# A change to a kernel

A Trainium2 kernel in raw Bass. Each change is traced through the code before it is run; then its result is given, and at the end why.

## The inputs

From the reference program:

~~~python
kernel_name = 'mk_gnn_resnorm_d4_gnn_r64_4beec7'
~~~

The reference program's inputs, by name, type and shape:

~~~text
x: float32 [100000, 64]
src: int32 [50000]
dst: int32 [50000]
edge_attr_32: float32 [50000, 32]
L0_gnn_ws0: float32 [64, 128]
L0_gnn_wn0: float32 [64, 128]
L0_gnn_b0: float32 [128]
L0_gnn_ws1: float32 [128, 128]
L0_gnn_wn1: float32 [128, 128]
L0_gnn_b1: float32 [128]
L0_gnn_ws2: float32 [128, 64]
L0_gnn_wn2: float32 [128, 64]
L0_gnn_b2: float32 [64]
L1_gnn_W1: float32 [64, 64]
L1_gnn_b1: float32 [64]
L1_gnn_W2: float32 [64, 64]
L1_gnn_b2: float32 [64]
L2_gnn_W1: float32 [64, 64]
L2_gnn_b1: float32 [64]
L2_gnn_W2: float32 [64, 64]
L2_gnn_b2: float32 [64]
L3_gnn_mW1: float32 [160, 128]
L3_gnn_mb1: float32 [128]
L3_gnn_mW2: float32 [128, 64]
L3_gnn_mb2: float32 [64]
L3_gnn_uW1: float32 [128, 128]
L3_gnn_ub1: float32 [128]
L3_gnn_uW2: float32 [128, 64]
L3_gnn_ub2: float32 [64]
~~~

## The kernel

This version passes the check below. Parts that the changes do not touch are left out, as marked.

~~~python
# ... lines 1 to 7 stand in the diff
P = 128
NT = 16
BN = P * NT
GT = 8
ET = 8
HT = 4
D = 64
# ... lines 15 to 20 left out
class Sizes:
    def __init__(self, nodes, edges):
        self.nodes, self.edges = nodes, edges
        self.nb = -(-nodes // BN) + 1
        self.nb += self.nb % 2
        self.tiles = self.nb * NT
        self.etiles = self.nb * ET
        assert self.etiles * P >= edges
        self.ix_columns = -(-self.etiles // IX) * IX
        self.rows = self.nb * BN
        assert nodes < self.rows - BN
        self.pad_node = (self.nb - 1) * BN
        self.wide = -(-(self.tiles + NT) // P) * P
def build(nc, z, a, out):
    ctx = ExitStack()
    NB = z.nb
    def sb(name, shape, dt=F32):
        return ctx.enter_context(nc.sbuf_tensor(name, shape, dt))
    def dram(name, shape, dt=F32):
        return nc.dram_tensor(name, shape, dt).ap()
# ... lines 41 to 44 left out
    def kept(name):
        return f"{name}_{current[0]}" if name[0:2] == "g_" else name
    def S(name):
        if name in POOL_DMAS:
            key = kept(name)
            if key not in soft:
                soft[key] = ctx.enter_context(nc.semaphore(key))
            return soft[key]
        if name not in names:
            names[name] = sets[current[0]][len(names)]
        return names[name]
    def since(name):
        return base.get(kept(name), 0) if name in POOL_DMAS else first[0]
    def carry(name, count):
        base[kept(name)] = since(name) + count
# ... lines 60 to 67 left out
    def now(uses):
        return uses + (1 + first[0])
    def before(uses):
        return uses + first[0]
    def landed(name, uses, dmas=1):
        return uses * (16 * dmas) + (16 * dmas + since(name))
    s1_t, n1_t = dram("s1_t", [z.rows, H]), dram("n1_t", [z.rows, H])
    s2_t, n2_t = dram("s2_t", [z.rows, D]), dram("n2_t", [z.rows, D])
    x1_t, y1_t, y2_t = (dram(n, [z.rows, D]) for n in ("x1_t", "y1_t", "y2_t"))
# ... lines 77 to 82 stand in the diff
    def block_of(table, m, width):
        return table[bass.ds(m * BN, BN), :].rearrange("(p j) f -> p (j f)", p=P)
    src_ix = sb("src_ix", [P, z.ix_columns], I32)
    dst_ix = sb("dst_ix", [P, z.ix_columns], I32)
    dst_f = sb("dst_f", [P, z.etiles])
    window = sb("window", [P, 2, z.wide])
    slots = sb("slots", [1, 2, z.tiles], I32)
    flag = sb("flag", [1, 4], I32)
    deg = sb("deg", [P, z.tiles])
    invdeg = sb("invdeg", [P, z.tiles])
    dis = sb("dis", [P, z.tiles])
    ident = sb("ident", [P, P])
    iota = sb("iota", [P, P])
    eps_c = sb("eps_c", [P, 1])
    w0 = sb("w0", [P, H])
    w1 = sb("w1", [P, 2 * H])
    w2 = sb("w2", [P, H])
    wg1, wg2, wi1, wi2 = (sb(n, [P, P]) for n in ("wg1", "wg2", "wi1", "wi2"))
    wm1 = sb("wm1", [P, H])
    wm1e = sb("wm1e", [P, H])
    wm2 = sb("wm2", [P, P])
    wu1, wu2 = sb("wu1", [P, H]), sb("wu2", [P, P])
    b0c, bg1c, bi1c, bm1c, bu1c = (sb(n, [P, 1]) for n in ("b0c", "bg1c", "bi1c", "bm1c", "bu1c"))
    b1r, b2r, bg2r, bi2r, bm2r, bu2r = (
        sb(n, [P, w]) for n, w in (("b1r", H), ("b2r", D), ("bg2r", D), ("bi2r", D), ("bm2r", D), ("bu2r", D)))
    ps_all = ctx.enter_context(nc.psum_tensor("ps_all", [P, 8 * 512], F32))
    ps = [ps_all[:, 512 * i:512 * (i + 1)] for i in range(8)]
    def work(name, bytes_):
        return sb(name, [P, bytes_ // 4])
    HOT = 2 * 2 * GT * P
    RING_D, RING_H = RING * (D + 1), RING * H
    arena = sb("arena", [P, RING_D + 2 * HOT])
    ring = arena[:, 0:RING_H]
    load_a = [work(f"load_a{u}", NT * H * 4) for u in range(2)]
    load_b = [work(f"load_b{u}", NT * D * 4) for u in range(2)]
    store_a = [work(f"store_a{u}", NT * H * 4) for u in range(2)]
    store_b = [work(f"store_b{u}", NT * H * 4) for u in range(2)]
    tmp = [[work(f"tmp{k}{q}", 2048) for q in range(2)] for k in range(2)]
# ... lines 121 to 126 stand in the diff
    def setup():
        pro = ExitStack()
        def tb(name, shape, dt=F32):
            return pro.enter_context(nc.sbuf_tensor(name, shape, dt))
        E = z.etiles
        ring_i = ring[:, :].bitcast(I32)
        used = [0]
        def part(n, dt=I32):
# ... lines 135 to 137 left out
            return v if dt == I32 else v.bitcast(dt)
# ... lines 139 to 148 left out
        sc_i = tb("sc_i", [32, 6, 32], I32)
        viol = tb("viol", [P, 4])
        kw = tb("kw", [P, z.wide // P], I32)
        kw2 = tb("kw2", [P, z.wide // P], I32)
        tid = tb("tid", [P, z.wide // P])
        win_g = tb("win_g", [P, 2, 2, P], I32)
        win_f = tb("win_f", [P, 2, 2, P])
        iota_i = tb("iota_i", [P, P], I32)
        tid_i = tb("tid_i", [P, z.wide // P], I32)
        zero_i = tb("zero_i", [1, 2 * NT], I32)
        steps = E // CH
        NW = z.wide // P
        with nc.Block() as block:
            n_loads = [0]
            @block.sync
            def _(sp):
# ... lines 165 to 199 left out
                NR = z.tiles - NT
                sp.dma_start(win_d[NT:z.tiles], pref_d[0, 0:NR]).then_inc(S("tabs2"), 16)
                sp.dma_start(win_d[0:NT].rearrange("(o n) -> o n", o=1), zero_i[:, 0:NT]).then_inc(S("tabs2"), 16)
                for k in range(2):
                    sp.dma_start(slot_d[k, NT:z.tiles], pref_d[1 + k, 0:NR]).then_inc(S("tabs2"), 16)
                    sp.dma_start(slot_d[k:k + 1, 0:NT], zero_i[:, 0:NT]).then_inc(S("tabs2"), 16)
                left = z.wide - z.tiles
                for at in range(0, left, NT):
                    n = min(NT, left - at)
                    sp.dma_start(win_d[z.tiles + at:z.tiles + at + n].rearrange("(o n) -> o n", o=1), zero_i[:, 0:n]).then_inc(S("tabs2"), 16)
                sp.wait_ge(S("tabs2"), 16 * (6 + len(range(0, left, NT))))
# ... lines 211 to 217 left out
            def _(pool):
# ... lines 219 to 232 left out
                for c in range(NW):
                    if c >= 2:
                        pool.wait_ge(S("winf"), c - 1)
                    for k, ix in enumerate((kw, kw2)):
                        pool.indirect_dma_start(
                            out=win_g[:, c % 2, k, :], out_offset=None, in_=a["dst_rows"],
                            in_offset=bass.IndirectOffsetOnAxis(ap=ix[:, c:c + 1], axis=0)).then_inc(S(f"wing{c % 2}"), 16)
            @block.vector
            def _(ve):
# ... lines 242 to 262 left out
                step(V.tensor_scalar(tid[:, :], tid[:, :], float(-P), float(P * NT), ALU.mult, ALU.add))
# ... lines 264 to 308 left out
                step(V.tensor_scalar(sc[:, CC, :], sc[:, 11, :], float(z.tiles - NT), None, ALU.is_lt))
# ... lines 310 to 355 left out
    g_mask = sb("g_mask", [P, P])
    g_dst = sb("g_dst", [P, P], I32)
    g_small = sb("g_small", [P, 4])
    g_ix = sb("g_ix", [P, 3], I32)
    BIG = 1 << 22
    class General:
        def __init__(self, sums, width, table=None, direct=None):
            self.sums, self.width, self.table, self.direct = sums, width, table, direct
        def sync(self, sp):
            W = self.width
            sp.wait_ge(S("g_zero"), now(0))
            with sp.Fori(0, z.nb) as m:
                sp.dma_start(block_of(self.sums, m, W), store_a[0][:, 0:NT * W]).then_inc(S("g_cleared"), 16)
            def tile(m, t):
                k = m * ET + t
                sp.wait_ge(S("g_same"), before(k))
                sp.dma_start(g_dst[:, :], a["dst_rows"][bass.ds(k, 1), :].rearrange("o e -> (o e)").partition_broadcast(P)).then_inc(S("g_dst"), 16)
                if self.direct is not None:
                    sp.wait_ge(S("g_sum"), before(k))
                    block = self.direct[bass.ds(m * ET * P, ET * P), :].rearrange("(p t) f -> p t f", t=ET)
                    sp.dma_start(g_rows[:, 0:W], block[:, t, :]).then_inc(S("g_direct"), 16)
            with sp.Fori(0, NB) as m:
                for t in range(ET):
                    tile(m, t)
        def gpsimd(self, pool):
# ... lines 381 to 385 left out
            pool.wait_ge(S("g_cleared"), before(16 * z.nb))
            with pool.Fori(0, z.etiles) as k:
                pool.wait_ge(S("g_ix"), now(k))
                gate(pool)
                if self.table is not None:
                    pool.wait_ge(S("g_sum"), before(k))
                    gate(pool)
                    pool.indirect_dma_start(out=g_rows[:, 0:W], out_offset=None, in_=self.table,
                                            in_offset=bass.IndirectOffsetOnAxis(ap=g_ix[:, 0:1], axis=0)).then_inc(S("g_rows"), 16)
                pool.indirect_dma_start(out=g_old[:, 0:W], out_offset=None, in_=self.sums,
                                        in_offset=bass.IndirectOffsetOnAxis(ap=g_ix[:, 1:2], axis=0)).then_inc(S("g_old"), 16)
                pool.wait_ge(S("g_new"), now(k))
                gate(pool)
                pool.indirect_dma_start(out=self.sums, out_offset=bass.IndirectOffsetOnAxis(ap=g_ix[:, 2:3], axis=0),
                                        in_=g_new[:, 0:W], in_offset=None, bounds_check=z.rows - 1,
                                        oob_is_err=False).then_inc(S("g_put"), 16)
                pool.wait_ge(S("g_put"), landed("g_put", k))
                pool.sem_inc(S("g_stored"), 1)
            pool.sem_inc(S("g_all"), 1)
        def vector(self, ve):
            W = self.width
            V = nc.vector
            V.memset(store_a[0][:, 0:NT * W], 0.0).then_inc(S("g_zero"), 1)
# ... lines 409 to 411 left out
            with ve.Fori(0, z.etiles) as k:
# ... lines 413 to 420 left out
                V.tensor_scalar(g_same[:, :], g_dst[:, :], dst_f[:, bass.ds(k, 1)], None, ALU.is_equal).then_inc(S("g_same"), 1)
# ... lines 422 to 424 left out
                step(V.tensor_scalar(g_small[:, 1:2], dst_ix[:, bass.ds(k, 1)], 0.0, None, ALU.add))
                step(V.scalar_tensor_tensor(g_small[:, 2:3], g_small[:, 0:1], float(BIG), g_small[:, 1:2], ALU.mult, ALU.add))
                step(V.tensor_scalar(g_ix[:, 0:1], src_ix[:, bass.ds(k, 1)], 0.0, None, ALU.add))
                step(V.tensor_scalar(g_ix[:, 1:2], dst_ix[:, bass.ds(k, 1)], 0.0, None, ALU.add))
                V.tensor_copy(g_ix[:, 2:3], g_small[:, 2:3]).then_inc(S("g_ix"), 1)
                ve.wait_ge(S("g_sum"), now(k))
                ve.wait_ge(S("g_old"), landed("g_old", k))
                V.tensor_tensor(g_new[:, 0:W], ps[0][:, 0:W], g_old[:, 0:W], ALU.add).then_inc(S("g_new"), 1)
        def tensor(self, pe):
# ... lines 434 to 436 left out
            with pe.Fori(0, z.etiles) as k:
                pe.wait_ge(S("g_same"), now(k))
                pe.wait_ge(S("g_new"), before(k))
                if self.table is not None or self.direct is not None:
                    pe.wait_ge(S("g_rows" if self.direct is None else "g_direct"), landed("g_rows" if self.direct is None else "g_direct", k))
                pe.matmul(ps[0][:, 0:W], g_same[:, :], g_rows[:, 0:W], start=True, stop=True).then_inc(S("g_sum"), 1)
    def pass_over(p):
        if p.table is not None:
            for u in range(2):
                carry(f"rows{u}", 16 * ET * (NB // 2))
# ... lines 447 to 455 left out
    TURN = 4
    def bodies(eng, body, by=2, behind=2):
        n = (NB - behind) // by
        with eng.Fori(0, n) as it:
            for v in range(by):
                body(it * by + v, it * (by // 2) + v // 2, v % 2)
        for m in range(n * by, NB):
            body(m, m // 2, m % 2)
    def exists(m):
        return not isinstance(m, int) or m < NB
    def exists_before(m):
        return not isinstance(m, int) or m > 0
# ... lines 468 to 475 left out
    def gather_pool(pool, table, W, pitch, last_sum):
        def block(m, v, i, c):
            if v % 4 == 0:
                pool.wait_ge(S("ix"), landed("ix", c))
            if not isinstance(m, int) or m >= 2:
                pool.wait_ge(S(f"rows{v % 2}"), landed(f"rows{v % 2}", i - 1, ET))
            if not isinstance(m, int) or m >= RB:
                pool.wait_ge(S(last_sum), before(m - 5))
            gate(pool)
            for t in range(ET):
                at = v * ET + t
                pool.indirect_dma_start(
                    out=slot_rows(at, W, pitch), out_offset=None, in_=table,
                    in_offset=bass.IndirectOffsetOnAxis(ap=ix_now[:, at:at + 1], axis=0)).then_inc(S(f"rows{v % 2}"), 16)
        for m in range(min(RB, NB)):
            block(m, m, m // 2, m // 4)
        n = max(NB - RB, 0) // RB
# ... lines 493 to 496 left out
        for m in range((n + 1) * RB, NB):
            block(m, m % RB, m // 2, m // 4)
    def hot_matrices(at, q):
        return arena[:, at:at + HOT].rearrange("p (q k j n) -> p q k j n", q=2, k=2, j=GT)[:, q]
    def one_hots(ve, m, q, at):
        V = nc.vector
        V.tensor_tensor(hot_matrices(at, q),
# ... lines 504 to 509 stand in the diff
            return ap.rearrange("p (o w) -> p o w", o=1).to_broadcast([P, 2, W])
        places = [nc.values_load_multi_w_load_instructions(
            slots[0:1, k, bass.ds(m * NT + first, n)], engines=(mybir.EngineType.PE,), min_val=0, max_val=RING - 1,
            skip_runtime_bounds_check_because="the table holds remainders by RING")[1] for k in range(2)]
        for j in tiles:
            for k in range(2):
                rows = ring[:, bass.ds(places[k][j - first] * W, W)]
                wide = W == D and j % GT < GT - 1
                last = pe.matmul(out(j, 2) if wide else out(j, 1), hot_matrices(at, j // GT)[:, k, j % GT, :],
                                 both(rows) if wide else rows, start=(k == 0), stop=(k == 1))
        return last
    def group(ap, q, W=D):
        return ap[:, q * GT * W:(q + 1) * GT * W]
    def tiles3(ap, W=D):
        return ap.rearrange("p (j w) -> p j w", w=W)
    def per_node(table, m, q):
        return table[:, bass.ds(m * NT + q * GT, GT)].unsqueeze(2).to_broadcast([P, GT, D])
    def row(b, W=D, n=GT):
        return b[:, :].unsqueeze(1).to_broadcast([P, n, W])
    def general_sums(u, W):
        return ring[:, u * NT * H:u * NT * H + NT * W]
    def norm_center(ve, m, pre, act_groups=()):
# ... lines 532 to 540 left out
        for q in range(2):
            if q not in act_groups:
                ve.wait_ge(S(f"nm{q}"), now(m))
                V.tensor_tensor(tiles3(tmp[0][q][:, :]), tiles3(pre(q)),
                                stat[:, q, 1, :].unsqueeze(2).to_broadcast([P, GT, D]), ALU.add).then_inc(S(f"xc{q}"), 1)
    def norm_square(act, m, q, pre, by_act=False, adds=False):
        A = nc.scalar
        if by_act:
            act.wait_ge(S(f"nm{q}"), now(m))
            for j in range(GT):
                last = A.activation(store_a[1][:, (NT + q * GT + j) * D:(NT + q * GT + j + 1) * D], pre(q)[:, j * D:(j + 1) * D], ACT.Square,
                                    bias=stat[:, q, 1, j:j + 1], accum_out=stat[:, q, 2, j:j + 1])
            last.then_inc(S(f"vs{q}"), 1)
        elif adds:
            act.wait_ge(S(f"xc{q}"), now(m))
            act.wait_ge(S(f"sd{q}"), before(m))
            for j in range(GT):
# ... lines 558 to 568 left out
    def norm_apply(act, m, q, pre, to):
        act.wait_ge(S(f"shift{q}"), now(m))
        for j in range(GT):
# ... lines 572 to 574 left out
    def norm_var(ve, m, act_groups=()):
# ... lines 576 to 579 left out
    def norm_out(ve, m, to, act_groups=()):
# ... lines 581 to 586 left out
        for q in range(2):
# ... lines 588 to 590 left out
            else:
                V.tensor_tensor(tiles3(group(to, q)), tiles3(tmp[0][q][:, :]),
                                stat[:, q, 4, :].unsqueeze(2).to_broadcast([P, GT, D]), ALU.mult).then_inc(S(f"out{q}"), 1)
# ... lines 594 to 598 left out
    class Pass:
# ... lines 600 to 607 left out
        def load_block(self, sp, m, u):
            for table, buf, W in self.loads:
                sp.dma_start(buf[u][:, 0:NT * W], block_of(table, m, W)).then_inc(S(f"in{u}"), 16)
        def load_sums(self, sp, m, u):
            sp.dma_start(general_sums(u, self.W), block_of(self.gen.sums, m, self.W)).then_inc(S(f"sums{u}"), 16)
        def load_index(self, sp, c):
            sp.dma_start(ix_now[:, bass.ds((c % 2) * IX, IX)], src_ix[:, bass.ds(c * IX, IX)]).then_inc(S("ix"), 16)
        def sync_rows_first(self, sp):
            self.load_index(sp, 0)
        def sync_rows(self, sp, m, i, u, v):
            if v % 4 == 0 and exists(m + 4):
                c = m // 4 if isinstance(m, int) else self.chunk
                if not isinstance(m, int) or m > 0:
                    sp.wait_ge(S(self.last_sum), before(m))
                sp.wait_ge(S("ix"), landed("ix", c))
                self.load_index(sp, c + 1)
        def sync_loop(self, sp, windows):
            if windows:
                self.sync_rows_first(sp)
            for u in range(2):
# ... lines 628 to 633 stand in the diff
                    self.sync_rows(sp, m, i, u, v)
                if exists(m + 2):
                    for name in self.consumed:
                        sp.wait_ge(S(name), now(m))
                    self.load_block(sp, m + 2, u)
                    if not windows:
                        self.load_sums(sp, m + 2, u)
                for table, buf, W, signals in self.stores:
# ... lines 642 to 647 stand in the diff
                for v in range(4):
                    body(it * 4 + v, it * 2 + v // 2, v % 2, v)
            for m in range(n * 4, NB):
# ... lines 651 to 656 stand in the diff
            eng.wait_ge(S(f"put{u}"), before(i * 16 * len(self.stores)))
        def sums_here(self, ve, m, i, u, q, windows):
            if windows:
                ve.wait_ge(S(f"agg{q}"), now(m))
                return ps[q][:, 0:GT * D]
            ve.wait_ge(S(f"sums{u}"), landed(f"sums{u}", i))
            return group(general_sums(u, D), q)
        def rows_in(self, pe, i, u):
            pe.wait_ge(S(f"rows{u}"), landed(f"rows{u}", i, ET))
        def collect(self, pe, m, i, u, q):
            if not exists(m):
                return
            if q == 0:
                self.rows_in(pe, i, u)
            pe.wait_ge(S(f"hot{q}"), now(m))
            pe.wait_ge(S(f"mean{q}"), before(m))
            sums(pe, m, range(q * GT, q * GT + GT), lambda j, n: ps[q][:, (j % GT) * D:(j % GT + n) * D],
                 D, self.hot_at(u)).then_inc(S(f"agg{q}"), 1)
# ... lines 675 to 682 stand in the diff
                one_hots(ve, m, q, self.hot_at(u))
# ... lines 684 to 689 stand in the diff
            for q in range(2):
                self.hot_ahead(ve, m, u, q, windows)
        def take(self, ve, m, i, u, q, windows):
            pass
        def take_block(self, ve, m, i, u, windows):
            for q in range(2):
                self.take(ve, m, i, u, q, windows)
        def vector_loop(self, ve, windows):
            for m in range(self.ahead - 1):
                self.hots(ve, m, m, windows)
            self.take_block(ve, 0, 0, 0, windows)
            self.hots(ve, self.ahead - 1, (self.ahead - 1) % 2, windows)
            bodies(ve, lambda m, i, u: self.vector(ve, m, i, u, windows), by=TURN if windows else 2)
        def scalar_loop(self, act, windows):
            bodies(act, lambda m, i, u: self.scalar(act, m, i, u, windows), by=TURN if windows else 2)
        def front(self, pe, m, i, u, windows):
            pass
        def tensor_loop(self, pe, windows):
            if windows:
                for q in range(2):
                    self.collect(pe, 0, 0, 0, q)
            self.front(pe, 0, 0, 0, windows)
            bodies(pe, lambda m, i, u: self.tensor(pe, m, i, u, windows), by=TURN if windows else 2)
        def gpsimd_windows(self, pool):
            gather_pool(pool, self.table, self.W, self.pitch, self.last_sum)
        def emit(self):
            self.other = next_pass(self.number)
            with nc.Block() as block:
                @block.sync
                def _(sp):
                    def general():
                        self.gen.sync(sp)
                        sp.wait_ge(S("g_all"), now(0))
                        self.sync_loop(sp, False)
                    both_ways(sp, general, lambda: self.sync_loop(sp, True))
# ... lines 725 to 743 left out
    def pair_transposes(pe, src, bank):
        for r in range(GT // 2):
            last = pe.transpose(bank[:, r * P:(r + 1) * P], src[:, r * P:(r + 1) * P], ident[:, :])
        return last
    def pair_products(pe, lhs, w, bank):
        for r in range(GT // 2):
            last = pe.matmul(bank[:, r * P:(r + 1) * P], lhs[:, r * P:(r + 1) * P], w[:, :], start=True, stop=True)
        return last
    class Sage2(Pass):
# ... lines 753 to 755 left out
        def take_block(self, ve, m, i, u, windows):
            V = nc.vector
            if not exists(m):
# ... lines 759 to 770 left out
            norm_center(ve, m, pre_of)
        def vector(self, ve, m, i, u, windows):
            V = nc.vector
            self.stored(ve, i, u)
            norm_out(ve, m, store_a[u])
            self.take_block(ve, *later(m, i, u), windows)
            self.hots_ahead(ve, m, u, windows)
# ... lines 778 to 786 stand in the diff
            for q in range(2):
                act.wait_ge(S(f"tr{q}"), now(m))
                act.wait_ge(S(f"mm{q}"), before(m))
                nc.scalar.activation(tp[q][:, :], ps[2 + q], ACT.Copy).then_inc(S(f"ev{q}"), 1)
# ... lines 791 to 796 stand in the diff
                    self.collect(pe, *later(m, i, u), q)
        def tensor(self, pe, m, i, u, windows):
            for q in range(2):
                pe.wait_ge(S(f"out{q}"), now(m))
                pe.wait_ge(S(f"ev{q}"), before(m))
                pair_transposes(pe, group(store_a[u], q), ps[2 + q]).then_inc(S(f"tr{q}"), 1)
            for q in range(2):
# ... lines 804 to 807 left out
    class Gcn1(Pass):
# ... lines 809 to 811 left out
        def take_block(self, ve, m, i, u, windows):
            V = nc.vector
            if not exists(m):
# ... lines 815 to 828 left out
            self.stored(ve, i, u)
            for q in range(2):
                ve.wait_ge(S(f"mm{q}"), now(m))
                V.tensor_tensor(tiles3(group(store_b[u], q)), tiles3(ps[4 + q]), per_node(dis, m, q), ALU.mult).then_inc(S(f"y{q}"), 1)
        def scalar(self, act, m, i, u, windows):
            for q in range(2):
# ... lines 835 to 840 stand in the diff
            if windows:
                self.collect(pe, *later(m, i, u), 0)
            for q in range(2):
                pe.wait_ge(S(f"pre{q}"), now(m))
                pe.wait_ge(S(f"ev{q}"), before(m))
                pair_transposes(pe, tmp[1][q], ps[2 + q]).then_inc(S(f"tr{q}"), 1)
# ... lines 847 to 854 left out
    class Gcn2(Pass):
# ... lines 856 to 860 left out
        def take_block(self, ve, m, i, u, windows):
            V = nc.vector
            if not exists(m):
# ... lines 864 to 882 left out
        def vector(self, ve, m, i, u, windows):
            self.take_block(ve, *later(m, i, u), windows)
            if not exists(m + 1):
                norm_out(ve, m, None, (0, 1))
            self.hots_ahead(ve, m, u, windows)
        def scalar_loop(self, act, windows):
            for q in range(2):
                norm_square(act, 0, q, self.pre(0), True)
            super().scalar_loop(act, windows)
        def scalar(self, act, m, i, u, windows):
            norm_root(act, m)
            self.stored(act, i, u)
            for q in range(2):
                norm_apply(act, m, q, self.pre(u), store_a[u])
            if exists(m + 1):
                for q in range(2):
                    norm_square(act, m + 1, q, self.pre(1 - u), True)
# ... lines 900 to 908 left out
    class Gin(Pass):
# ... lines 910 to 912 left out
        def take(self, ve, m, i, u, q, windows):
            if not exists(m):
# ... lines 915 to 918 left out
            nc.vector.tensor_tensor(load_a[q][:, 0:GT * D], agg, group(load_b[u], q), ALU.add).then_inc(S(f"mean{q}"), 1)
# ... lines 920 to 935 left out
        def first_layer(self, act, m):
            if not exists(m):
                return
            for q in range(2):
                act.wait_ge(S(f"tr{q}"), now(m))
                act.wait_ge(S(f"hid{q}"), before(m))
                nc.scalar.activation(tp[q][:, :], ps[2 + q], ACT.Copy).then_inc(S(f"ev{q}"), 1)
            for q in range(2):
# ... lines 944 to 951 stand in the diff
                act.wait_ge(S(f"sum{q}"), now(m))
                nc.scalar.activation(tmp[1][q][:, :], tmp[0][q][:, :], ACT.Relu).then_inc(S(f"last{q}"), 1)
            for q in range(2):
# ... lines 955 to 960 stand in the diff
                pe.wait_ge(S(f"ev{q}"), before(m))
                pair_transposes(pe, load_a[q], ps[2 + q]).then_inc(S(f"tr{q}"), 1)
            for q in range(2):
                pe.wait_ge(S(f"ev{q}"), now(m))
                pe.wait_ge(S(f"relu{q}"), before(m))
                pe.matmul(ps[4 + q], wi1[:, :], tp[q][:, :], start=True, stop=True).then_inc(S(f"hid{q}"), 1)
# ... lines 967 to 982 left out
    class Chunks(Pass):
        last_sum = "agg3"
        hot_used = ("agg1", "agg3")
        def collect_chunk(self, pe, m, i, u, c):
            if not exists(m):
# ... lines 988 to 990 left out
            if c % 2 == 0:
                pe.wait_ge(S(f"hot{c // 2}"), now(m))
            pe.wait_ge(S(f"mean{c}"), before(m))
            W = self.pitch
            sums(pe, m, range(c * CT, c * CT + CT), lambda j, n: ps[c][:, (j % CT) * W:(j % CT + n) * W],
                 W, self.hot_at(u)).then_inc(S(f"agg{c}"), 1)
# ... lines 997 to 999 left out
    class Sage0(Chunks):
# ... lines 1001 to 1005 left out
        def load_block(self, sp, m, u):
            sp.dma_start(load_a[u][0:D, :], a["x_cols"][:, bass.ds(m * BN, BN)]).then_inc(S(f"in{u}"), 16)
        def take(self, ve, m, i, u, q, windows):
            if not exists(m):
                return
            V = nc.vector
            for c in (2 * q, 2 * q + 1):
                cols = lambda t: t[:, bass.ds(m * NT + c * CT, CT)]
# ... lines 1014 to 1019 left out
                else:
                    ve.wait_ge(S(f"sums{u}"), landed(f"sums{u}", i))
# ... lines 1022 to 1029 left out
        def vector_loop(self, ve, windows):
# ... lines 1031 to 1035 left out
            super().vector_loop(ve, windows)
# ... lines 1037 to 1040 left out
                V.tensor_tensor(tiles3(store_a[u][:, c * 512:(c + 1) * 512], H), tiles3(ps[7], H), row(b1r, H, CT), ALU.add).then_inc(S(f"s1{c}"), 1)
            self.stored(ve, i, u)
            for q in range(2):
                own(2 * q)
                self.hot_ahead(ve, m, u, q, windows)
                own(2 * q + 1)
                self.take(ve, *later(m, i, u), q, windows)
# ... lines 1048 to 1053 stand in the diff
            def evacuate(c):
                act.wait_ge(S(f"tr{c}"), now(m))
                A.activation(load_a[u][D:P, c * 512:(c + 1) * 512], ps[4][D:P, :], ACT.Copy).then_inc(S(f"ev{c}"), 1)
            def hidden(c):
                act.wait_ge(S(f"hid{c}"), now(m))
                act.wait_ge(S(f"nmm{(c + 2) % 4}"), now(m) if c >= 2 else before(m))
                A.activation(tp[c % 2][:, :], ps[5], ACT.Relu, bias=b0c[:, :]).then_inc(S(f"rel{c}"), 1)
            def neighbours(c):
                act.wait_ge(S(f"nmm{c}"), now(m))
                A.activation(store_b[u][:, c * 512:(c + 1) * 512], ps[6], ACT.Copy).then_inc(S(f"n1{c}"), 1)
            evacuate(0)
            for c in range(4):
                if c < 3:
                    evacuate(c + 1)
# ... lines 1068 to 1073 stand in the diff
                pe.wait_ge(S(f"{name}{(c + 3) % 4}"), now(m) if c else before(m))
            pe.wait_ge(S(f"rel{c}"), now(m))
            former("n1")
            tile_products(pe, tp[c % 2], w1[:, 0:H], ps[6])
            former("s1")
            tile_products(pe, tp[c % 2], w1[:, H:2 * H], ps[7]).then_inc(S(f"nmm{c}"), 1)
# ... lines 1080 to 1082 left out
        def front(self, pe, m, i, u, windows):
            if not exists(m):
# ... lines 1085 to 1114 left out
    class Sage1(Chunks):
# ... lines 1116 to 1122 left out
        def take(self, ve, m, i, u, q, windows):
            if not exists(m):
                return
            self.inputs_in(ve, i, u)
            for c in (2 * q, 2 * q + 1):
# ... lines 1128 to 1130 left out
                else:
                    ve.wait_ge(S(f"sums{u}"), landed(f"sums{u}", i))
                    agg = general_sums(u, H)[:, c * 512:(c + 1) * 512]
                ve.wait_ge(S(f"tr{c}"), before(m))
                for r in range(CT):
                    last = nc.vector.scalar_tensor_tensor(
                        tmp[c % 2][q][:, r * P:(r + 1) * P], agg[:, r * P:(r + 1) * P],
                        invdeg[:, bass.ds(m * NT + c * CT + r, 1)], load_a[u][:, (c * CT + r) * P:(c * CT + r + 1) * P],
# ... lines 1139 to 1149 left out
        def scalar(self, act, m, i, u, windows):
            A = nc.scalar
            self.stored(act, i, u)
            def hidden(c):
                act.wait_ge(S(f"tr{c}"), now(m))
                act.wait_ge(S(f"mm{c}"), before(m))
                A.activation((tp, tq)[c // 2][c % 2][:, :], ps[4 + c % 2], ACT.Relu).then_inc(S(f"rel{c}"), 1)
            def neighbours(c):
                act.wait_ge(S(f"s2{c}"), now(m))
                A.activation(tiles3(store_b[u][:, c * 256:(c + 1) * 256]), tiles3(ps[6 + c % 2], H)[:, :, D:H], ACT.Copy).then_inc(S(f"n2{c}"), 1)
            hidden(0)
            hidden(1)
            neighbours(0)
            neighbours(1)
            hidden(2)
            hidden(3)
            neighbours(2)
            neighbours(3)
# ... lines 1168 to 1181 left out
    class Messages(Pass):
        def emit(self):
            other = next_pass(self.number)
            gathered = store_a
            with nc.Block() as block:
                @block.sync
                def _(sp):
                    start_at_one(sp, other)
                    def general():
                        def index(c):
                            for buf, ix in ((ix_now, src_ix), (ix_dst, dst_ix)):
                                sp.dma_start(buf[:, bass.ds((c % 2) * IX, IX)], ix[:, bass.ds(c * IX, IX)]).then_inc(S("ix"), 16)
                        def edges(m, u):
                            sp.dma_start(load_a[u][0:DE, 0:ET * P], a["edge_cols"][:, bass.ds(m * ET * P, ET * P)]).then_inc(S(f"in{u}"), 16)
# ... lines 1196 to 1199 left out
                        def body(m, i, u, v, c):
                            if v % 4 == 0 and exists(m + 4):
                                sp.wait_ge(S("tr1"), before(m))
                                sp.wait_ge(S("ix"), landed("ix", c, 2))
                                index(c + 1)
                            if exists(m + 2):
# ... lines 1206 to 1208 left out
                            sp.dma_start(msg_t[bass.ds(m * ET * P, ET * P), :].rearrange("(p t) f -> p (t f)", p=P),
                                         store_b[u][:, 0:ET * D]).then_inc(S(f"put{u}"), 16)
                        n = (NB - 2) // 4
# ... lines 1212 to 1214 left out
                        for m in range(n * 4, NB):
                            body(m, m // 2, m % 2, m, m // 4)
                        for u in range(2):
                            sp.wait_ge(S(f"put{u}"), before(16 * (NB // 2)))
                    both_ways(sp, general, lambda: None)
                @block.gpsimd
                def _(pool):
                    def general():
                        def body(m, v, c):
                            if v % 4 == 0:
                                pool.wait_ge(S("ix"), landed("ix", c, 2))
                            for h in range(2):
                                pool.wait_ge(S(f"tr{h}"), before(m))
                                gate(pool)
                                for t in range(HT):
                                    for k, ix in enumerate((ix_now, ix_dst)):
                                        to, at = t * P + k * D, v * ET + h * HT + t
                                        pool.indirect_dma_start(
                                            out=gathered[h][:, to:to + D], out_offset=None, in_=x3_t,
                                            in_offset=bass.IndirectOffsetOnAxis(ap=ix[:, at:at + 1], axis=0)).then_inc(S(f"pair{h}"), 16)
                        if NB >= RB:
                            with pool.Fori(0, NB // RB) as it:
                                for v in range(RB):
                                    body(it * RB + v, v, it * 2 + v // 4)
                        for m in range(NB // RB * RB, NB):
# ... lines 1240 to 1242 left out
                def _(ve):
                    def general():
# ... lines 1245 to 1252 left out
                        bodies(ve, body)
                    both_ways(ve, general, lambda: None)
                @block.scalar
                def _(act):
                    def general():
                        def body(m, i, u):
                            for h in range(2):
                                act.wait_ge(S(f"tr{h}"), now(m))
                                nc.scalar.activation(tp[h][:, :], ps[h], ACT.Copy).then_inc(S(f"ev{h}"), 1)
# ... lines 1262 to 1264 left out
                        bodies(act, body)
                    both_ways(act, general, lambda: None)
                @block.tensor
                def _(pe):
                    def general():
                        def body(m, i, u):
                            for h in range(2):
                                pe.wait_ge(S(f"pair{h}"), landed(f"pair{h}", m, 2 * HT))
                                pe.wait_ge(S(f"ev{h}"), before(m))
                                tile_transposes(pe, gathered[h], ps[h]).then_inc(S(f"tr{h}"), 1)
                            pe.wait_ge(S(f"in{u}"), landed(f"in{u}", i))
# ... lines 1276 to 1284 left out
                        bodies(pe, body)
                    both_ways(pe, general, lambda: None)
    class Update(Pass):
# ... lines 1288 to 1290 left out
        MINE = GT * P
        def pairs(self, u, h):
            return store_a[h][:, NT * D + u * 512:NT * D + (u + 1) * 512]
# ... lines 1294 to 1297 left out
        def wait_former(self, eng, signal, kind, c, m, windows):
            s = c % 2
            if kind == "m":
                eng.wait_ge(S(f"m{signal}{s}"), before(m + 2))
                if not isinstance(m, int) or m > 0:
# ... lines 1303 to 1305 left out
            elif windows and exists(m + 2):
# ... lines 1307 to 1309 left out
        def load_index(self, sp, c):
            for buf, ix in ((ix_now, src_ix), (ix_dst, dst_ix)):
                sp.dma_start(buf[:, bass.ds((c % 2) * IX, IX)], ix[:, bass.ds(c * IX, IX)]).then_inc(S("ix"), 16)
        def load_edges(self, sp, n, u):
            sp.dma_start(self.edges(u)[0:DE, :], a["edge_cols"][:, bass.ds(n * ET * P, ET * P)]).then_inc(S(f"edges{u}"), 16)
# ... lines 1315 to 1321 left out
        def sync_rows(self, sp, m, i, u, v):
            if exists(m + 3):
                sp.wait_ge(S("mhid1"), now(m + 1))
                self.load_edges(sp, m + 3, 1 - u)
            if v % 4 == 0 and exists(m + 4):
                c = m // 4 if isinstance(m, int) else self.chunk
                sp.wait_ge(S("agg1"), before(m))
                sp.wait_ge(S("ix"), landed("ix", c, 2))
                self.load_index(sp, c + 1)
        def gpsimd_windows(self, pool):
            def block(m, v, i, c):
                u = v % 2
                if v % 4 == 0:
                    pool.wait_ge(S("ix"), landed("ix", c, 2))
                if not isinstance(m, int) or m >= 2:
                    pool.wait_ge(S(f"pair{u}"), landed(f"pair{u}", i - 1, 2 * ET))
# ... lines 1338 to 1340 left out
                for h in range(2):
                    for t in range(HT):
                        for k, ix in enumerate((ix_now, ix_dst)):
                            to, at = t * P + k * D, v * ET + h * HT + t
                            pool.indirect_dma_start(
                                out=self.pairs(u, h)[:, to:to + D], out_offset=None, in_=x3_t,
                                in_offset=bass.IndirectOffsetOnAxis(ap=ix[:, at:at + 1], axis=0)).then_inc(S(f"pair{u}"), 16)
            for m in range(min(RB, NB)):
                block(m, m, m // 2, m // 4)
            n = max(NB - RB, 0) // RB
# ... lines 1351 to 1354 left out
            for m in range((n + 1) * RB, NB):
                block(m, m % RB, m // 2, m // 4)
        def message(self, ve, m, h):
            n = m + 2
            ve.wait_ge(S(f"mmm{h}"), now(n))
            nc.vector.tensor_tensor(tiles3(ring[:, bass.ds((n % RB) * (ET * D) + h * HT * D, HT * D)]),
                                    tiles3(ps[6 + h], P)[:, :, 0:D], row(bm2r, D, HT), ALU.add).then_inc(S(f"msum{h}"), 1)
        def messages(self, ve, m, windows):
            if windows and exists(m + 2):
                for h in range(2):
                    self.message(ve, m, h)
        def take(self, ve, m, i, u, q, windows):
            if not exists(m):
# ... lines 1368 to 1372 left out
        def vector_loop(self, ve, windows):
# ... lines 1374 to 1382 left out
            bodies(ve, lambda m, i, u: self.vector(ve, m, i, u, windows), by=TURN if windows else 2, behind=4)
# ... lines 1384 to 1404 left out
        def own(self, act, m, i, u):
            if not exists(m):
                return
            self.inputs_in(act, i, u)
            for q in range(2):
                for s in range(2):
                    act.wait_ge(S(f"utr{s}"), before(m * 2))
                nc.scalar.activation(tiles3(load_a[q][:, 0:self.MINE], P)[:, :, 0:D], tiles3(group(load_b[u], q)), ACT.Copy).then_inc(S(f"own{q}"), 1)
        def turned(self, act, kind, c, m, windows):
# ... lines 1414 to 1416 left out
            nc.scalar.activation(tp[s][:, :], ps[2 + s], ACT.Copy).then_inc(S(f"{kind}ev{s}"), 1)
# ... lines 1418 to 1422 left out
        def message_units(self, act, m, windows):
            if windows and exists(m + 2):
# ... lines 1425 to 1428 left out
        def scalar_loop(self, act, windows):
            for m in (-2, -1):
                self.message_units(act, m, windows)
            self.own(act, 0, 0, 0)
            self.message_units(act, 0, windows)
            bodies(act, lambda m, i, u: self.scalar(act, m, i, u, windows), by=TURN if windows else 2, behind=4)
        def scalar(self, act, m, i, u, windows):
            self.turned(act, "u", 0, m, windows)
            for c in range(4):
                if c < 3:
                    self.turned(act, "u", c + 1, m, windows)
                self.bent(act, "u", c, m, windows)
            self.own(act, *later(m, i, u))
            self.message_units(act, m + 1, windows)
            for q in range(2):
                norm_square(act, m, q, pre_of)
            norm_root(act, m)
        def turn(self, pe, kind, c, m, i, u, windows):
            n, s = self.use(kind, c, m), c % 2
            if kind == "m":
                pe.wait_ge(S(f"pair{u}"), landed(f"pair{u}", i + 1, 2 * ET))
# ... lines 1450 to 1456 left out
        def hidden(self, pe, kind, c, m, i, u, windows):
# ... lines 1458 to 1460 left out
            if kind == "m":
                pe.wait_ge(S(f"edges{u}"), landed(f"edges{u}", i + 1))
# ... lines 1463 to 1474 left out
        def collect(self, pe, m, i, u, q):
            if not exists(m):
# ... lines 1477 to 1479 left out
            pe.wait_ge(S(f"hot{q}"), now(m))
            pe.wait_ge(S(f"mean{q}"), before(m))
            sums(pe, m, range(q * GT, q * GT + GT), lambda j, n: ps[q][:, (j % GT) * D:(j % GT + n) * D],
                 D, self.hot_at(u)).then_inc(S(f"agg{q}"), 1)
        def tensor_loop(self, pe, windows):
# ... lines 1485 to 1494 left out
            bodies(pe, lambda m, i, u: self.tensor(pe, m, i, u, windows), by=TURN if windows else 2)
        def tensor(self, pe, m, i, u, windows):
            both = windows and exists(m + 2)
# ... lines 1498 to 1545 left out
    class Degrees(Pass):
        loads = ()
        stores = ()
        def emit(self):
            other = next_pass(self.number)
            with nc.Block() as block:
                @block.sync
                def _(sp):
                    start_at_one(sp, other)
                    def general():
                        self.gen.sync(sp)
                        sp.wait_ge(S("g_all"), now(0))
                        with sp.Fori(0, NB) as m:
                            sp.wait_ge(S("deg"), before(m))
                            self.load_sums(sp, m, 0)
                        sp.wait_ge(S("deg"), now(NB - 1))
# ... lines 1562 to 1566 left out
                def _(ve):
                    def general():
                        self.gen.vector(ve)
                        with ve.Fori(0, NB) as m:
                            ve.wait_ge(S("sums0"), landed("sums0", m))
                            nc.vector.tensor_scalar(deg[:, bass.ds(m * NT, NT)], tiles3(general_sums(0, D))[:, :, 0], 0.0, None, ALU.add).then_inc(S("deg"), 1)
# ... lines 1573 to 1593 left out
def kernel(**inputs):
# ... lines 1595 to 1602 left out
    x_rows = np.ascontiguousarray(x_pad.reshape(z.nb, NT, P, D).transpose(0, 2, 1, 3)).reshape(z.rows, D)
    x_cols = np.ascontiguousarray(x_pad.T)
    src_pad = np.zeros(E, np.int32)
    src_pad[:z.edges] = src
    dst_pad = np.full(E + P, z.pad_node, np.int32)
# ... lines 1608 to 1623 left out
    got = np.asarray(r.results[0]["out"]).reshape(z.nb, P, NT, D).transpose(0, 2, 1, 3).reshape(z.rows, D)
    return np.ascontiguousarray(got[BN:BN + z.nodes])
~~~

## The check

Each version is built for the chip and then run in the instruction-level simulator with its race detector on. The run must end, and the outputs must be finite and agree with the reference within bounds. A version can fail by a data race, a semaphore race, a deadlock, NaN or inf, wrong values, a read of memory that it has not written, or a refusal by the build. The simulator fills memory that was never written with NaN and refuses most reads of bytes that still belong to an earlier tile.

## Change 1, to the kernel above

~~~diff
--- before.py
+++ after.py
@@ -1,7 +1,7 @@
 import concourse.bass as bass
 from concourse import mybir
 from contextlib import ExitStack
-F32, BF16, I32 = mybir.dt.float32, mybir.dt.bfloat16, mybir.dt.int32
+F32, BF16, I32, F8 = mybir.dt.float32, mybir.dt.bfloat16, mybir.dt.int32, mybir.dt.float8e4
 ALU = mybir.AluOpType
 ACT = mybir.ActivationFunctionType
 AX = mybir.AxisListType
@@ -77,6 +77,7 @@
     x2_t, x3_t = dram("x2_t", [z.rows, D]), dram("x3_t", [z.rows, D])
     msg_t = dram("msg_t", [z.etiles * P, D])
     sums_t, sums2_t = dram("sums_t", [z.rows, D]), dram("sums2_t", [z.rows, H])
+    hot_d = dram("hot_d", [z.nb * P, 2 * GT * NT * P // GT], F8)
     win_d = dram("win_d", [z.wide], I32)
     slot_d = dram("slot_d", [2, z.wide], I32)
     pref_d = dram("pref_d", [3, 32 * 32], I32)
@@ -121,6 +122,7 @@
     tp = [work(f"tp{q}", 2048) for q in range(2)]
     tq = [work(f"tq{q}", 2048) for q in range(2)]
     stat = sb("stat", [P, 2, 6, GT])
+    bytes8 = [sb(f"bytes8_{u}", [P, HOT], F8) for u in range(2)]
     sq = [work(f"sq{q}", 2048) for q in range(2)]
     ix_now = sb("ix_now", [P, 2 * IX], I32)
     ix_dst = sb("ix_dst", [P, 2 * IX], I32)
@@ -504,6 +506,10 @@
                         iota[:, :].unsqueeze(1).unsqueeze(1).to_broadcast([P, 2, GT, P]),
                         window[:, :, bass.ds(m * NT + q * GT, GT)].unsqueeze(3).to_broadcast([P, 2, GT, P]),
                         ALU.is_equal).then_inc(S(f"hot{q}"), 1)
+    def kept_matrices(u, q):
+        return bytes8[u][:, :].rearrange("p (q k j n) -> p q k j n", q=2, k=2, j=GT)[:, q]
+    def kept_block(m):
+        return hot_d[bass.ds(m * P, P), :]
     def sums(pe, m, tiles, out, W, at):
         first, n = tiles[0], len(tiles)
         def both(ap):
@@ -628,6 +634,8 @@
                 self.load_block(sp, u, u)
                 if not windows:
                     self.load_sums(sp, u, u)
+            if windows and self.from_kept:
+                self.load_kept_first(sp)
             start_at_one(sp, self.other)
             def body(m, i, u, v):
                 if windows:
@@ -642,6 +650,8 @@
                     for name in signals:
                         sp.wait_ge(S(name), now(m))
                     sp.dma_start(block_of(table, m, W), buf[u][:, 0:NT * W]).then_inc(S(f"put{u}"), 16)
+                if windows:
+                    self.sync_hot(sp, m, i, u)
             n = (NB - 4) // 4
             with sp.Fori(0, n) as it:
                 self.chunk = it
@@ -651,6 +661,9 @@
                 body(m, m // 2, m % 2, m)
             for u in range(2):
                 sp.wait_ge(S(f"put{u}"), before(16 * len(self.stores) * (NB // 2)))
+        def sync_hot(self, sp, m, i, u):
+            if self.from_kept:
+                self.load_kept_next(sp, m, u)
         def inputs_in(self, eng, i, u):
             eng.wait_ge(S(f"in{u}"), landed(f"in{u}", i, len(self.loads)))
         def stored(self, eng, i, u):
@@ -675,8 +688,9 @@
         def hot_at(self, u):
             return RING_D + u * HOT if self.double else RING_H
         hot_used = ("agg0", "agg1")
+        from_kept = False
         def hot(self, ve, m, u, q, windows):
-            if windows and exists(m):
+            if windows and exists(m) and not self.from_kept:
                 back = 2 if self.double else 1
                 if not isinstance(m, int) or m >= back:
                     ve.wait_ge(S(self.hot_used[q]), before(m + (1 - back)))
@@ -684,6 +698,29 @@
         def hots(self, ve, m, u, windows):
             for q in range(2):
                 self.hot(ve, m, u, q, windows)
+        def load_kept(self, sp, m, u):
+            sp.dma_start(bytes8[u][:, :], kept_block(m)).then_inc(S(f"kept{u}"), 16)
+        def load_kept_first(self, sp):
+            for m in range(4):
+                if m >= 2:
+                    for q in range(2):
+                        sp.wait_ge(S(f"hot{q}"), now(m - 2))
+                self.load_kept(sp, m, m % 2)
+        def load_kept_next(self, sp, m, u):
+            if exists(m + 4):
+                for q in range(2):
+                    sp.wait_ge(S(f"hot{q}"), now(m + 2))
+                self.load_kept(sp, m + 4, u)
+        def widen(self, act, m, i, u, windows):
+            if not windows or not exists(m):
+                return
+            act.wait_ge(S(f"kept{u}"), landed(f"kept{u}", i))
+            for q in range(2):
+                if not isinstance(m, int) or m >= 2:
+                    act.wait_ge(S(self.hot_used[q]), before(m - 1))
+                nc.scalar.activation(hot_matrices(self.hot_at(u), q), kept_matrices(u, q), ACT.Copy).then_inc(S(f"hot{q}"), 1)
+        def widen_ahead(self, act, m, i, u, windows):
+            self.widen(act, m + 3, i + 1 + u, 1 - u, windows)
         def hot_ahead(self, ve, m, u, q, windows):
             self.hot(ve, m + self.ahead, (u + self.ahead) % 2, q, windows)
         def hots_ahead(self, ve, m, u, windows):
@@ -778,9 +815,13 @@
             for q in range(2):
                 ve.wait_ge(S(f"mm{q}"), now(m))
                 V.tensor_tensor(tiles3(group(store_b[u], q)), tiles3(ps[4 + q]), per_node(dis, m, q), ALU.mult).then_inc(S(f"y{q}"), 1)
+        from_kept = True
         def scalar_loop(self, act, windows):
+            for m in range(2):
+                self.widen(act, m, 0, m, windows)
             for q in range(2):
                 norm_square(act, 0, q, pre_of, adds=True)
+            self.widen(act, 2, 1, 0, windows)
             super().scalar_loop(act, windows)
         def scalar(self, act, m, i, u, windows):
             norm_root(act, m)
@@ -791,6 +832,7 @@
             if exists(m + 1):
                 for q in range(2):
                     norm_square(act, m + 1, q, pre_of, adds=True)
+            self.widen_ahead(act, m, i, u, windows)
         def front(self, pe, m, i, u, windows):
             if windows:
                 for q in range(2):
@@ -835,6 +877,12 @@
                 act.wait_ge(S(f"tr{q}"), now(m))
                 act.wait_ge(S(f"mm{q}"), before(m))
                 nc.scalar.activation(tp[q][:, :], ps[2 + q], ACT.Relu, bias=bg1c[:, :]).then_inc(S(f"ev{q}"), 1)
+            self.widen_ahead(act, m, i, u, windows)
+        from_kept = True
+        def scalar_loop(self, act, windows):
+            for m in range(3):
+                self.widen(act, m, m // 2, m % 2, windows)
+            super().scalar_loop(act, windows)
         def front(self, pe, m, i, u, windows):
             if not exists(m):
                 return
@@ -944,8 +992,12 @@
                 act.wait_ge(S(f"hid{q}"), now(m))
                 act.wait_ge(S(f"mm{q}"), before(m))
                 nc.scalar.activation(tq[q][:, :], ps[4 + q], ACT.Relu, bias=bi1c[:, :]).then_inc(S(f"relu{q}"), 1)
+        from_kept = True
         def scalar_loop(self, act, windows):
+            for m in range(2):
+                self.widen(act, m, 0, m, windows)
             self.first_layer(act, 0)
+            self.widen(act, 2, 1, 0, windows)
             super().scalar_loop(act, windows)
         def scalar(self, act, m, i, u, windows):
             for q in range(2):
@@ -955,6 +1007,7 @@
                 norm_square(act, m, q, pre_of)
             self.first_layer(act, m + 1)
             norm_root(act, m)
+            self.widen_ahead(act, m, i, u, windows)
         def tensor(self, pe, m, i, u, windows):
             for q in range(2):
                 pe.wait_ge(S(f"mean{q}"), now(m))
@@ -1048,6 +1101,23 @@
         def scalar_loop(self, act, windows):
             nc.scalar.activation(stat[:, 1, 4, 0:1], eps_c[:, :], ACT.Relu)
             super().scalar_loop(act, windows)
+        def hot(self, ve, m, u, q, windows):
+            if windows and (not isinstance(m, int) or 2 <= m < NB):
+                ve.wait_ge(S(f"narrow{q}"), before(m - 1))
+            super().hot(ve, m, u, q, windows)
+        def narrow(self, act, m, i, u, q):
+            act.wait_ge(S(f"hot{q}"), now(m))
+            act.wait_ge(S(f"stow{u}"), before(i * 16))
+            nc.scalar.activation(kept_matrices(u, q), hot_matrices(self.hot_at(u), q), ACT.Copy, saturate=False).then_inc(S(f"narrow{q}"), 1)
+        def sync_hot(self, sp, m, i, u):
+            for q in range(2):
+                sp.wait_ge(S(f"narrow{q}"), now(m))
+            sp.dma_start(kept_block(m), bytes8[u][:, :]).then_inc(S(f"stow{u}"), 16)
+        def sync_loop(self, sp, windows):
+            super().sync_loop(sp, windows)
+            if windows:
+                for u in range(2):
+                    sp.wait_ge(S(f"stow{u}"), before(16 * (NB // 2)))
         def scalar(self, act, m, i, u, windows):
             A = nc.scalar
             self.stored(act, i, u)
@@ -1068,6 +1138,8 @@
                 hidden(c)
                 if c >= 1:
                     neighbours(c - 1)
+                if windows and c in (1, 3):
+                    self.narrow(act, m, i, u, c // 2)
             neighbours(3)
         def products(self, pe, m, c):
             def former(name):
~~~

### Trace

1. The diff, hunk by hunk.
   - An `F8` dtype is imported.
   - DRAM `hot_d` is [nb·128, 4096] in F8.
   - SBUF `bytes8[0..1]` is [128, HOT] in F8.
   - `kept_matrices` and `kept_block` are views.
   - `sync_loop` gains `load_kept_first` before `start_at_one` and `sync_hot` at the end of each window body.
   - `Pass` gains `from_kept`, the loads on `kept0/1`, and `widen`, which writes the arena's one-hots on ScalarE and increments `hot{q}`.
   - `Sage2`, `Gcn1` and `Gin` set `from_kept`; each widens blocks 0 to 2 first, then m+3 in each body.
   - `Sage0` gains `narrow{q}` (arena to `bytes8`), `stow{u}` (DMA to `hot_d`), a wait in `hot`, and a final wait on `stow`.

2. Shapes and space. HOT = 2·2·8·128 = 4096. `2 * GT * NT * P // GT` = 2·8·16·128/8 = 4096, so a `hot_d` row equals a `bytes8` row. The two new buffers take 8192 bytes per partition. RING is not printed, so no SBUF total can be formed.

3. Operand legality. `narrow` and `widen` are ScalarE copies between SBUF operands, with fp8 data on one side. A one-byte operand may start anywhere. The values are 0 and 1, which survive the narrowing. The DMAs are F8 to F8, so the sync queue need not cast. Whether the builder takes `saturate=False` is not shown.

4. Semaphore names. `sets[current[0]][len(names)]` supplies them. `Sage0` adds four names and each reader adds two. The set size is left out, so no finding rests on it.

5. Can two DMAs in flight fill one count? The Trainium skill's DMA page warns that a wait on a semaphore shared by DMAs in flight can be met by the later one. `stow{u}` for m follows `narrow(m)`, which waited `before(i * 16)`, so stow m-2 had landed. `kept{u}` for m+4 follows `hot{q}` at `now(m + 2)`, and that widen waited for the kept load of m+2. One DMA is in flight per name.

6. Are arena bytes overwritten early by `widen`? Block 2 reuses block 0's half and waits `before(1)` on `agg{q}`. Block m waits `before(m - 1)`, so agg(m-2) is complete. With the double layout this covers the earlier matmuls.

7. Start of a reader pass. Sync loads blocks 0 and 1. Widen(0) and widen(1) need only those loads and bring `hot{q}` to two uses. Sync then loads 2 and 3. Widen(2) needs agg(0), which PE collects before its loop from hot(0) and the gathered rows; the index load `sync_rows_first` was issued earlier. No cycle starts here, `load_kept_first` standing before `start_at_one` included.

8. End of a reader pass: does every widen have a load?
   - `load_kept_next` loads m+4 only if it exists. The sync loop has n = (NB-4)//4, so its largest symbolic m is at most NB-5 and m+4 at most NB-1. Loads cover blocks 0 to NB-1, NB/2 per `kept{u}`.
   - Scalar uses `bodies` with `by=TURN`, so n = (NB-2)//4.
   - For NB = 10, n = 2 and symbolic m runs 0 to 7. At m = 7, `widen_ahead` asks for block 10 with i = 3+1+1 = 5 and u = 0. `exists` returns True for any non-int.
   - `landed("kept0", 5)` then needs six loads, but only blocks 0, 2, 4, 6 and 8 were loaded, which is five. ScalarE waits for ever.
   - For NB = 8, n = 1, symbolic m ends at 3 and asks for block 6, which exists; later bodies carry ints.
   - So this hang occurs when NB mod 4 is 2. NB is even, and its value here is not worked out.

9. How far ahead does the vector engine build one-hots? `ahead` is set in omitted lines. `z.wide` rounds up `tiles + NT`, and the tail is zero-filled from `zero_i`. That margin of one block fits a symbolic `hot_ahead` at m+3 = NB. `vector_loop` builds blocks 0 to ahead-2, takes block 0, then builds ahead-1, which for 3 is block 2 waiting on agg(0). `Sage2.vector` takes m+1 before `hots_ahead`, which also matches 3. Whether `Sage0` uses 3 is an inference.

10. `Sage0` with `ahead` = 3, first trips.
   - Vector builds hots(0) and hots(1), takes block 0, then calls hots(2). For q = 1 the new line waits `narrow1` at `before(1)`, so narrow(0, q=1) must have run.
   - ScalarE issues that narrow at c = 3 of `scalar(0)`, after `neighbours(2)`, which waits `nmm2` at `now(0)`.
   - PE's `products(0, 2)` calls `former("s1")`, which for c = 2 waits `s1` of chunk (2+3)%4 = 1 at `now(0)`.
   - `s11` is incremented by vector's `own(1)` in body 0, which comes after the super loop's prologue.
   - Vector therefore waits for ScalarE, ScalarE for PE, and PE for a later vector instruction. This is a closed cycle.

11. `Sage0` with `ahead` = 2. hots(1) has no narrow wait. In body m, hot(m+2, q=0) needs narrow0(m), behind `neighbours(0)`; `own(0)` used the same products. hot(m+2, q=1) stands after `own(2)` and needs `neighbours(2)`, whose `s11` is already done by `own(1)`. The printed waits close, though PE's order in `front` and `tensor` is left out.

12. Remaining places. `narrow` reads after `hot{q}` at `now(m)`, and `before(m - 1)` in `Sage0.hot` stops an overwrite in the double layout. `stow` follows both narrows, and the end of `Sage0.sync_loop` waits for all NB/2 stores per half, so `hot_d` is written before a later pass reads it. No race or unwritten read shows.

13. Weighing. Data ordering holds. Two hangs remain: the prologue cycle of step 10, met on every schedule if `Sage0` builds three blocks ahead, and the unloaded block of step 8, met if NB mod 4 is 2. The first would come earlier. Both depend on values not worked out here, but the spare block in `z.wide` makes three ahead likely. The forecast is a deadlock.

Verdict before the run: it deadlocks (chance of passing: 30 in 100).

### Result

The version deadlocked.

~~~text
DeadlockException: Deadlock detected!
simulate(): machine quiescent with 9 timeline(s) still parked — deadlock:
  The program has branches, so an instruction said to be still to come may never run.
  Core 0: ACT is stuck at I-14939 (EventSemaphore, just before kernel.py:721): set1_18 (Sem196) is 401 and must be >= 417. PE I-24109 (Matmult, kernel.py:524) would add 1, but comes 801 instructions after I-17142, where PE is stuck; 15 more instructions would add to it.
  Core 0: SP is stuck at I-13297 (EventSemaphore, just before kernel.py:652): set1_11 (Sem189) is 49 and must be >= 50. PE I-31425 (Matmult, kernel.py:1034) would add 1, but comes 2039 instructions after I-17142, where PE is stuck; 21 more instructions would add to it.
  Core 0: PE is stuck at I-17142 (EventSemaphore, just before kernel.py:783): set1_11 (Sem189) is 49 and must be >= 50. SP I-17335 (ISA, kernel.py:66) would add 1, but comes 66 instructions after I-13297, where SP is stuck; 21 more instructions would add to it.
  Core 0: DVE is stuck at I-14530 (Reciprocal, kernel.py:592): set1_40 (Sem218) is 49 and must be >= 50. SP I-17393 (ISA, kernel.py:66) would add 1, but comes 95 instructions after I-13297, where SP is stuck; 18 more instructions would add to it.
  Core 0: PL is stuck at I-17204 (EventSemaphore, just before k
~~~

## Trying a fix

Step 8 found this fault. ACT's wait before `kernel.py:721`, `widen`, is on `kept0`: 401 is 1 + 25·16 and 417 needs a twenty-sixth load, so NB is 50 and symbolic m = 47 asks for block 50. A repair must keep symbolic m + 3 below NB.

~~~diff
--- before.py
+++ after.py
@@ -739,5 +739,6 @@
             bodies(ve, lambda m, i, u: self.vector(ve, m, i, u, windows), by=TURN if windows else 2)
         def scalar_loop(self, act, windows):
-            bodies(act, lambda m, i, u: self.scalar(act, m, i, u, windows), by=TURN if windows else 2)
+            bodies(act, lambda m, i, u: self.scalar(act, m, i, u, windows), by=TURN if windows else 2,
+                   behind=4 if windows and self.from_kept else 2)
         def front(self, pe, m, i, u, windows):
             pass
~~~

With `behind=4`, n = (50-4)//4 = 11, so symbolic m ends at 43 and asks for block 46. Bodies 44 to 49 carry ints, and `exists` stops requests past 49. `Sage2`, `Gcn1` and `Gin` share this line. Their 25 loads per half now match 25 widens. The remaining risk is that this hang hid a fault in `Gcn1` or `Gin`, whose tensor code is partly left out; passing seems likely. Chance of passing: 85 in 100.

The patched version passed the check.

The run confirms the bound: the window passes finish with the loads unchanged; on a chip it was not run. The patch cures the fault and adds no wait. It gives up only loop compactness: four more blocks of ScalarE code are unrolled in each of the three reader passes. "A repair must keep symbolic m + 3 below NB" is too strong: the last loop trip could instead skip `widen` for a block past the end.

## Why change 1 failed

The rule comes from the code: a wait needs as many increments as it counts, and `exists` cannot turn a request away while m is a loop variable. Before the change ScalarE looked at most one block ahead in these three passes, to m+1, which `behind=2` kept inside the block count. A chip would hang too; the Trainium skill's page on hangs names unsatisfiable semaphore waits as a cause.

The trace in hindsight. Step 8 decided it, and its condition held: 50 mod 4 = 2. Its hang is the reported one, at block 50 instead of its example's block 10.

Step 13 ranked the wrong fault first: "the spare block in `z.wide` makes three ahead likely". For `Sage0` the result refutes this: the hang stands in a pass that reads kept matrices, after `Sage0` stored them, so the cycle in step 10 did not occur. The patched version keeps the printed `narrow` wait and ran through, so it does not have that fault.

Steps 9 and 10 rested on the unprinted `ahead`; step 9 said so, and step 10 was conditional. The names in step 4 and `saturate=False` in step 3, both kept in the patched version, stopped neither the build nor the run.

To carry over. When a loop body is given a longer look-ahead, compare the largest symbolic index plus that look-ahead with the block count for each remainder of the unroll, especially where the existence test accepts any loop variable. Then count the producer's increments against the last wait.
